# A change to a kernel

A Trainium2 kernel in raw Bass for eight cores. Each change is traced through the code before it is run; then its result is given, and at the end why.

## The inputs

From the reference program:

~~~python
kernel_name = 'mk_seq_postln_d1_jaxref_1024_0634b2'
def setup_inputs(seed: int = 0):
    np.random.seed(seed)
    _w = jnp.asarray
    def _L0_attn_setup():
        import jax, jax.numpy as jnp
        import numpy as np
        B, S, E, H, D = (2, 2048, 1024, 16, 64)
        key = jax.random.key(seed)
        ks = jax.random.split(key, 9)
        sc = 0.02
        return {'x': jax.random.normal(ks[0], (B, S, E), dtype=jnp.float32), 'Wq': jax.random.normal(ks[1], (H, E, D), dtype=jnp.float32) * sc, 'bq': jax.random.normal(ks[2], (H, D), dtype=jnp.float32) * sc, 'Wk': jax.random.normal(ks[3], (H, E, D), dtype=jnp.float32) * sc, 'bk': jax.random.normal(ks[4], (H, D), dtype=jnp.float32) * sc, 'Wv': jax.random.normal(ks[5], (H, E, D), dtype=jnp.float32) * sc, 'bv': jax.random.normal(ks[6], (H, D), dtype=jnp.float32) * sc, 'Wo': jax.random.normal(ks[7], (E, E), dtype=jnp.float32) * sc, 'bo': jax.random.normal(ks[8], (E,), dtype=jnp.float32) * sc}
    _L0_attn_in = _L0_attn_setup()
    def _L0_ffn_setup():
        import jax, jax.numpy as jnp
        import numpy as np
        DIM = 1024
        HIDDEN = 3072
        SCALE = 1.0 / 127.0
        def _dequant(w_int, dtype):
            return w_int.astype(dtype) * jnp.asarray(SCALE, dtype)
        key = jax.random.key(seed)
        k_x, k_g, k_u, k_d = jax.random.split(key, 4)
        x = jax.random.normal(k_x, (4, 2048, DIM), dtype=jnp.float32)
        w_gate = jax.random.randint(k_g, (HIDDEN, DIM), -127, 128, dtype=jnp.int32)
        w_up = jax.random.randint(k_u, (HIDDEN, DIM), -127, 128, dtype=jnp.int32)
        w_down = jax.random.randint(k_d, (DIM, HIDDEN), -127, 128, dtype=jnp.int32)
        return {'x': x, 'w_gate': w_gate, 'w_up': w_up, 'w_down': w_down}
    _L0_ffn_in = _L0_ffn_setup()
    _d = {
        "L0_attn_x": _L0_attn_in["x"],
        "L0_attn_Wq": _L0_attn_in["Wq"],
        "L0_attn_bq": _L0_attn_in["bq"],
        "L0_attn_Wk": _L0_attn_in["Wk"],
        "L0_attn_bk": _L0_attn_in["bk"],
        "L0_attn_Wv": _L0_attn_in["Wv"],
        "L0_attn_bv": _L0_attn_in["bv"],
        "L0_attn_Wo": _L0_attn_in["Wo"],
        "L0_attn_bo": _L0_attn_in["bo"],
        "L0_ffn_w_gate": _L0_ffn_in["w_gate"],
        "L0_ffn_w_up": _L0_ffn_in["w_up"],
        "L0_ffn_w_down": _L0_ffn_in["w_down"],
    }
    _x0 = _d["L0_attn_x"]
    _d["L0_attn_x"] = jax.random.normal(jax.random.fold_in(jax.random.key(seed), 1), (4, 4096, 1024), dtype=_x0.dtype)
    del _x0
    return _d
~~~

## The kernel

This version passes the check below.

~~~python
import numpy as np
import ml_dtypes
from contextlib import ExitStack
import concourse.bass as bass
import concourse.mybir as mybir
from concourse.bass_utils import run_bass_kernel_spmd
F32 = mybir.dt.float32
BF16 = mybir.dt.bfloat16
I32 = mybir.dt.int32
AF = mybir.ActivationFunctionType
ALU = mybir.AluOpType
SEQ, EMB, NHEAD, DHEAD, HID = 4096, 1024, 16, 64, 3072
NPAIR, NEC, NHC = 8, 8, 24
NQ = 2048
NTC = SEQ // 128
SCALE = 0.125
FS2 = 1.0 / (127.0 * 127.0)
EPS = 1e-5
NSLOT = 12
LAG = 3
NY2 = 4
SBUF0 = 16512
KB = 1024
class Plan:
    def __init__(self):
        self.tiles = []
        self.blocks = []
        self.block_tiles = []
        self.units = []
        self.unit_no = {}
        self.pe = []
        self.act = []
        self.dve = []
        self.batches = []
        self.batch_of = {}
        self.masked = {}
        for p in range(NPAIR):
            for t in range(4):
                c = 8 * t
                own = [[(kc, 0, 512)] for kc in range(c + 1)]
                own += [[(c + 1, 0, 448), (c + 7, 448, 64)], [(c + 2, 0, 384), (c + 6, 384, 128)],
                        [(c + 3, 0, 320), (c + 5, 320, 192)], [(c + 4, 0, 256)]]
                first = len(self.tiles)
                for i, pieces in enumerate(own):
                    if i >= c:
                        self.masked[len(self.tiles)] = len(self.masked)
                    self.tiles.append((p, t, pieces, sum(x[2] for x in pieces), i))
                self.blocks.append((p, t))
                self.block_tiles.append(range(first, len(self.tiles)))
        for b, own in enumerate(self.block_tiles):
            for i in range(0, len(own) - 1, 4):
                group = list(own[i:i + 4] if i < len(own) - 5 else own[i:])
                self.batch_of.update(dict.fromkeys(group, len(self.batches)))
                self.batches.append((b, group))
        self._first_units()
        self._attention()
        self._network()
    def _first_units(self):
        for i in range(8):
            self._unit('K', 0, i)
            self._unit('V', 0, 2 * i)
            self._unit('V', 0, 2 * i + 1)
            if i % 2:
                self._unit('Q', 0, i // 2)
            if 1 <= i <= 4:
                self._unit('V', 1, i - 1)
    def _attention(self):
        n = len(self.tiles)
        units = self._beside()
        norms = {}
        sums, parts = [], []
        nxt = 0
        def unit(g, *u):
            if u[0] != 'B':
                while parts:
                    self.dve.append(('B', parts.pop(0)))
            self._unit(*u)
            if u[0] == 'W' and u[2] == 1:
                norms.setdefault(g, []).append(u[1])
        def batch():
            b, group = self.batches[nxt]
            self.pe.append(('PV', nxt))
            if group[-1] == self.block_tiles[b][-1]:
                self.dve.append(('D', b))
                sums.append(b)
        def invert():
            b = sums.pop(0)
            self.pe.append(('U', self._new('B', b)))
            parts.extend((b, i) for i in range(3))
        for g in range(0, n, 2):
            for m in (g, g + 1):
                self.pe.append(('S', m))
                self.act.append(('X', m))
            self.act.extend(('R', qt) for qt in norms.get(g - 2, ()))
            for m in (g - 2, g - 1):
                if m in self.masked:
                    self.dve.append(('M', m))
            if parts:
                self.dve.append(('B', parts.pop(0)))
            self.dve.extend(('N', qt) for qt in norms.get(g - 4, ()))
            if nxt < len(self.batches) and self.batches[nxt][1][-1] <= g + 1 - LAG:
                batch()
                nxt += 1
                continue
            if sums:
                invert()
            for _ in range(3):
                if units and units[0][0] < g + 2:
                    unit(g, *units.pop(0)[1])
        assert not units, units
        for m in (n - 2, n - 1):
            self.dve.append(('M', m))
        self.act.extend(('R', qt) for qt in norms.get(n - 2, ()))
        for m in (n - 4, n - 2):
            self.dve.extend(('N', qt) for qt in norms.get(m, ()))
        while sums:
            invert()
        unit(n, 'W', 8, 0)
        unit(n, 'W', 8, 1)
        unit(n, 'T', 7)
        while nxt < len(self.batches):
            batch()
            nxt += 1
        invert()
        self.dve.extend(('B', x) for x in parts)
    def _beside(self):
        def kq(p):
            return [('K', p, 0), ('K', p, 1), ('Q', p, 0), ('K', p, 2), ('K', p, 3), ('Q', p, 1),
                    ('K', p, 4), ('K', p, 5), ('Q', p, 2), ('K', p, 6), ('K', p, 7), ('Q', p, 3)]
        def v(g, first, last):
            return [('V', g, i) for i in range(first, last)]
        def rows(qts):
            out = []
            for qt in qts:
                out += [('W', qt, 0), ('W', qt, 1)]
                if qt:
                    out.append(('T', qt - 1))
            return out
        beside = [(0, 66, kq(1) + v(1, 4, 10)), (66, 134, v(1, 10, 16) + kq(2)),
                  (134, 202, kq(3) + v(2, 0, 6)), (202, 270, v(2, 6, 12) + kq(4)),
                  (270, 338, v(2, 12, 16) + kq(5) + v(3, 0, 2)), (338, 406, v(3, 2, 8) + kq(6)),
                  (406, 438, v(3, 8, 16)), (438, 474, kq(7)[:9]), (474, 490, kq(7)[9:]),
                  (494, 540, rows(range(8)))]
        out = []
        for first, last, units in beside:
            out += [(first + (last - first) / len(units) * i, u) for i, u in enumerate(units)]
        return out
    def _network(self):
        def waves(*ws):
            for w in ws:
                self.pe.append(('G', w))
                self.act.append(('G', w))
                self.dve.append(('H', w))
        waves(0, 1, 2)
        self.act.append(('R', 8))
        self.dve.append(('N', 8))
        for qt in range(9, 16):
            self._unit('W', qt, 0)
            self._unit('W', qt, 1)
            self.act.append(('R', qt))
            waves(2 * qt - 15)
            self.dve.append(('N', qt))
            self._unit('T', qt - 1)
            waves(2 * qt - 14)
        waves(17)
        self._unit('T', 15)
        waves(18)
        waves(*range(19, 48))
        for half in range(2):
            if half:
                waves(*range(48, 96))
            for qt in range(8 * half, 8 * half + 8):
                self._unit('Y', qt, 0)
                if qt % 8:
                    self.dve.append(('N', 16 + qt - 1))
                self._unit('Y', qt, 1)
                self.act.append(('R', 16 + qt))
            self.dve.append(('N', 16 + qt))
    def _new(self, *unit):
        self.unit_no[unit] = len(self.units)
        self.units.append(unit)
        return self.unit_no[unit]
    def _unit(self, *unit):
        u = self._new(*unit)
        self.pe.append(('U', u))
        self.dve.append(('E', u))
    def done(self, *unit):
        return self.unit_no[unit] + 1
def build():
    nc = bass.Bass("TRN2", target_bir_lowering=False)
    es = ExitStack()
    d = {}
    for name, shape, dt in [
        ('x', (8, 128, NEC, 512), F32), ('xq', (NQ, EMB), F32),
        ('wq', (NPAIR, 128, NEC, 128), F32), ('wk', (NPAIR, 128, NEC, 128), F32),
        ('wv', (4, 128, NEC, 256), F32), ('wo', (128, NPAIR, EMB), F32),
        ('bq', (128, NPAIR), F32), ('bk', (128, NPAIR), F32),
        ('bo', (128, EMB), F32), ('bv', (128, EMB), F32),
        ('wg', (NHC, 128, NEC, 128), I32), ('wu', (NHC, 128, NEC, 128), I32),
        ('wd', (128, NHC, EMB), I32),
        ('mk', (128, 64), BF16), ('ident', (128, 128), BF16),
        ('ones_col', (128, 32), BF16), ('pick', (128, 128), BF16),
    ]:
        d[name] = nc.dram_tensor(name, list(shape), dt, kind="ExternalInput").ap()
    y = nc.dram_tensor('y', [NQ, EMB], F32, kind="ExternalOutput").ap()
    es.enter_context(nc.sbuf_tensor('arena', [128, 207 * KB], mybir.dt.uint8))
    def place(name, kb, shape, dt):
        return nc.alloc_sbuf_tensor_at(name, list(shape), dt, offset=SBUF0 + int(kb * KB))
    o_allT = place('o_allT', 0, [128, NPAIR, NQ], BF16)
    x1T = place('x1T', 0, [128, NEC, NQ], BF16)
    xT = place('xT', 32, [128, NEC, SEQ], BF16)
    x1 = place('x1', 32, [128, 16, EMB], BF16)
    y2 = place('y2', 64, [128, NY2, EMB], F32)
    wgb = place('wgb', 80, [128, 4, NEC, 128], BF16)
    wub = place('wub', 88, [128, 4, NEC, 128], BF16)
    V2 = place('V2', 96, [128, 2, NTC, 256], BF16)
    wo_sb = place('wo_sb', 96, [128, NPAIR, EMB], BF16)
    hT = place('hT', 96, [128, NHC, 1024], BF16)
    K2T = place('K2T', 128, [128, 2, SEQ], BF16)
    y1 = place('y1', 128, [128, 2, EMB], F32)
    Q2T = place('Q2T', 144, [128, 2, NQ], BF16)
    wd_sb = place('wd_sb', 144, [128, NHC, EMB], BF16)
    wq_sb = place('wq_sb', 152, [128, 2, NEC, 128], BF16)
    wk_sb = place('wk_sb', 156, [128, 2, NEC, 128], BF16)
    wv_sb = place('wv_sb', 160, [128, 2, NEC, 256], BF16)
    xq_sb = place('xq_sb', 160, [128, 2, EMB], F32)
    PT = place('PT', 168, [128, NSLOT, 2, 512], BF16)
    o_sb = place('o_sb', 192, [128, 512], F32)
    rb_sb = place('rb_sb', 194, [128, 512], F32)
    den_sb = place('den_sb', 196, [128, 512], BF16)
    zeros = place('zeros', 197, [128, 512], BF16)
    bv_sb = place('bv_sb', 198, [128, EMB], F32)
    gs = place('gs', 198, [128, 2, 512], BF16)
    bo_sb = place('bo_sb', 202, [128, EMB], F32)
    pick_sb = place('pick_sb', 206, [128, 128], BF16)
    ident = place('ident_sb', 206.25, [128, 128], BF16)
    mask_sb = place('mask_sb', 206.5, [128, 64], BF16)
    onescol = place('onescol', 206.625, [128, 32], BF16)
    bq_sb = place('bq_sb', 206.6875, [128, NPAIR], F32)
    bk_sb = place('bk_sb', 206.71875, [128, NPAIR], F32)
    eps_sb = place('eps_sb', 206.75, [128, 1], F32)
    st = place('st', 206.78125, [128, 2, 2, 6], F32)
    mv = place('mv', 206.875, [128, 2, 2], F32)
    ln_sb = place('ln_sb', 206.90625, [128, 2, 1], F32)
    rs = place('rs', 206.9375, [128, 2, 1], F32)
    ps_s = [es.enter_context(nc.psum_tensor(f'ps_s{i}', [128, 2, 512], F32)) for i in range(2)]
    ps_u = [es.enter_context(nc.psum_tensor(f'ps_u{i}', [128, 512], F32)) for i in range(2)]
    ps_o = es.enter_context(nc.psum_tensor('ps_o', [128, 512], F32))
    ps_den = es.enter_context(nc.psum_tensor('ps_den', [128, 512], F32))
    def own(ec, qt):
        return xT[:, ec, qt * 1024:(qt + 1) * 1024].rearrange("p (c k) -> p c k", k=128)[:, :, 0:64]
    def hslot(hc):
        return (hc + 8) % NHC
    plan = Plan()
    ntile = len(plan.tiles)
    def sem(name):
        return es.enter_context(nc.semaphore(name))
    sem_const = sem('sem_const')
    sem_bo = sem('sem_bo')
    sem_zero = sem('sem_zero')
    sem_xin = [sem(f'sem_xin{i}') for i in range(8)]
    sem_wk = [sem(f'sem_wk{i}') for i in range(2)]
    sem_wq = [sem(f'sem_wq{i}') for i in range(2)]
    sem_wv = [sem(f'sem_wv{i}') for i in range(2)]
    sem_wo = sem('sem_wo')
    sem_wgu = [sem(f'sem_wgu{i}') for i in range(4)]
    sem_wd = sem('sem_wd')
    sem_xq = [sem(f'sem_xq{i}') for i in range(2)]
    sem_unit = sem('sem_unit')
    sem_ev = sem('sem_ev')
    sem_s = sem('sem_s')
    sem_exp = sem('sem_exp')
    sem_mask = sem('sem_mask')
    sem_pv = sem('sem_pv')
    sem_den = sem('sem_den')
    sem_o = sem('sem_o')
    sem_rb = sem('sem_rb')
    sem_on = sem('sem_on')
    sem_xqb = sem('sem_xqb')
    sem_bn = sem('sem_bn')
    sem_mv = sem('sem_mv')
    sem_ln = sem('sem_ln')
    sem_rs = sem('sem_rs')
    sem_n = sem('sem_n')
    sem_g = sem('sem_g')
    sem_u = sem('sem_u')
    sem_silu = sem('sem_silu')
    sem_h = sem('sem_h')
    sem_y = [sem(f'sem_y{i}') for i in range(NY2)]
    consts = [('bq', bq_sb), ('bk', bk_sb), ('bv', bv_sb), ('mk', mask_sb), ('pick', pick_sb),
              ('ones_col', onescol), ('ident', ident)]
    with nc.Block() as block:
        @block.sync
        def _(sp):
            for name, dst in consts:
                sp.dma_start(dst[:], d[name]).then_inc(sem_const, 16)
            sp.wait_ge(sem_xin[7], 16)
            sp.dma_start(bo_sb[:], d['bo']).then_inc(sem_bo, 16)
            for qt in range(16):
                if qt < 2:
                    sp.wait_ge(sem_unit, plan.done('V', 3, 15))
                else:
                    sp.wait_ge(sem_ev, plan.done('W', qt - 2, 1))
                sp.dma_start(xq_sb[:, qt % 2], d['xq'][qt * 128:(qt + 1) * 128]).then_inc(
                    sem_xq[qt % 2], 16)
            for j in range(16):
                sp.wait_ge(sem_n, 16 + j + 1)
                sp.dma_start(y[j * 128:(j + 1) * 128], y2[:, j % NY2]).then_inc(sem_y[j % NY2], 16)
            for i in range(NY2):
                sp.wait_ge(sem_y[i], 16 * (16 // NY2))
        @block.gpsimd
        def _(pool):
            def load_qk(p):
                if p >= 2:
                    pool.wait_ge(sem_unit, plan.done('K', p - 2, 7))
                    pool.wait_ge(sem_unit, plan.done('Q', p - 2, 3))
                pool.dma_start(wk_sb[:, p % 2], d['wk'][p]).then_inc(sem_wk[p % 2], 16)
                pool.dma_start(wq_sb[:, p % 2], d['wq'][p]).then_inc(sem_wq[p % 2], 16)
            def load_v(g):
                if g >= 2:
                    pool.wait_ge(sem_unit, plan.done('V', g - 2, 15))
                pool.dma_start(wv_sb[:, g % 2], d['wv'][g]).then_inc(sem_wv[g % 2], 16)
            def load_x(b):
                pool.dma_start(xT[:, :, b * 512:(b + 1) * 512], d['x'][b]).then_inc(sem_xin[b], 16)
            def add_bias(qt):
                pool.wait_ge(sem_xq[qt % 2], 16 * (qt // 2 + 1))
                pool.tensor_add(xq_sb[:, qt % 2], xq_sb[:, qt % 2], bo_sb[:]).then_inc(sem_xqb, 1)
            def load_gu(i):
                if i >= 4:
                    pool.wait_ge(sem_u, 2 * (i - 3))
                hc = i % NHC
                pool.dma_start(wgb[:, i % 4], d['wg'][hc]).then_inc(sem_wgu[i % 4], 16)
                pool.dma_start(wub[:, i % 4], d['wu'][hc]).then_inc(sem_wgu[i % 4], 16)
            pool.memset(zeros[:], 0.0).then_inc(sem_zero, 1)
            pool.memset(eps_sb[:], EPS).then_inc(sem_zero, 1)
            pool.dma_start(wk_sb[:, 0], d['wk'][0]).then_inc(sem_wk[0], 16)
            load_x(0)
            load_v(0)
            load_x(1)
            load_v(1)
            pool.dma_start(wq_sb[:, 0], d['wq'][0]).then_inc(sem_wq[0], 16)
            for b in range(2, 8):
                load_x(b)
            load_qk(1)
            load_v(2)
            load_qk(2)
            load_qk(3)
            load_v(3)
            for p in range(4, NPAIR):
                load_qk(p)
            pool.wait_ge(sem_pv, plan.batch_of[plan.block_tiles[4 * 5 + 3][-1]] + 1)
            pool.dma_start(wo_sb[:], d['wo']).then_inc(sem_wo, 16)
            pool.wait_ge(sem_bo, 16)
            add_bias(0)
            add_bias(1)
            pool.wait_ge(sem_unit, plan.done('K', 7, 7))
            pool.wait_ge(sem_unit, plan.done('Q', 7, 3))
            for i in range(4):
                load_gu(i)
            for qt in range(2, 10):
                add_bias(qt)
            for qt in range(10, 16):
                load_gu(qt - 6)
                add_bias(qt)
            pool.wait_ge(sem_pv, len(plan.batches))
            pool.wait_ge(sem_n, 16)
            for c in range(6):
                pool.dma_start(wd_sb[:, 4 * c:4 * c + 4],
                               d['wd'][:, 4 * c:4 * c + 4]).then_inc(sem_wd, 16)
                load_gu(10 + c)
            for i in range(16, 2 * NHC):
                load_gu(i)
        @block.tensor
        def _(pe):
            def project(unit, ps):
                kind, a, i = unit
                if kind == 'K':
                    pe.wait_ge(sem_wk[a % 2], 16 * (a // 2 + 1))
                    if a == 0:
                        pe.wait_ge(sem_xin[i], 16)
                    for ec in range(NEC):
                        inst = pe.matmul(ps[:], wk_sb[:, a % 2, ec, :],
                                         xT[:, ec, i * 512:(i + 1) * 512],
                                         start=(ec == 0), stop=(ec == NEC - 1))
                elif kind == 'Q':
                    pe.wait_ge(sem_wq[a % 2], 16 * (a // 2 + 1))
                    for ec in range(NEC):
                        inst = pe.matmul(ps[:].rearrange("p (c k) -> p c k", k=64),
                                         wq_sb[:, a % 2, ec, :], own(ec, i),
                                         start=(ec == 0), stop=(ec == NEC - 1))
                else:
                    pe.wait_ge(sem_wv[a % 2], 16 * (a // 2 + 1))
                    for h in range(2):
                        c = 2 * i + h
                        for ec in range(NEC):
                            inst = pe.matmul(ps[:, h * 256:(h + 1) * 256],
                                             xT[:, ec, c * 128:(c + 1) * 128],
                                             wv_sb[:, a % 2, ec, :],
                                             start=(ec == 0), stop=(ec == NEC - 1))
                return inst
            def rows_out(unit, ps):
                _, qt, half = unit
                pe.wait_ge(sem_wo, 16)
                pe.wait_ge(sem_on, 4 * 7 + qt // 4 + 1)
                for hdc in range(NPAIR):
                    inst = pe.matmul(ps[:], o_allT[:, hdc, qt * 128:(qt + 1) * 128],
                                     wo_sb[:, hdc, half * 512:(half + 1) * 512],
                                     start=(hdc == 0), stop=(hdc == NPAIR - 1))
                return inst
            def transposed(qt, ps):
                pe.wait_ge(sem_n, qt + 1)
                out = ps[:].bitcast(BF16).rearrange("p (e k) -> p e k", k=128)
                for ec in range(NEC):
                    inst = pe.transpose(out[:, ec, :], x1[:, qt, ec * 128:(ec + 1) * 128], ident[:])
                return inst
            def down(unit, ps):
                _, qt, half = unit
                if qt % 8 == 0 and half == 0:
                    pe.wait_ge(sem_h, 48 * (qt // 8 + 1))
                    pe.wait_ge(sem_wd, 16 * 6)
                for hc in range(NHC):
                    inst = pe.matmul(ps[:], hT[:, hslot(hc), (qt % 8) * 128:(qt % 8 + 1) * 128],
                                     wd_sb[:, hc, half * 512:(half + 1) * 512],
                                     start=(hc == 0), stop=(hc == NHC - 1))
                return inst
            def scores(g):
                p, t, pieces, _, place = plan.tiles[g]
                if place == 0:
                    pe.wait_ge(sem_ev, plan.done('K', p, 2 * t + 1))
                    pe.wait_ge(sem_ev, plan.done('Q', p, t))
                if g >= 2:
                    pe.wait_ge(sem_exp, g - 1)
                for kc, c0, n in pieces:
                    for h in range(2):
                        r = slice(64 * h, 64 * h + 64)
                        inst = pe.matmul(ps_s[g % 2][:, h, c0:c0 + n],
                                         K2T[r, p % 2, kc * 128:(kc + 1) * 128],
                                         Q2T[r, p % 2, (t + 1) * 512 - n:(t + 1) * 512],
                                         start=True, stop=True, tile_position=(64 * h, 0))
                inst.then_inc(sem_s, 1)
            def products(n):
                b, group = plan.batches[n]
                p, t = plan.blocks[b]
                last = plan.block_tiles[b][-1]
                if plan.tiles[group[0]][4] == 0:
                    pe.wait_ge(sem_ev, plan.done('V', p // 2, 4 * t + 3))
                    if b:
                        pe.wait_ge(sem_o, b)
                        pe.wait_ge(sem_den, b)
                for g in group:
                    if g in plan.masked:
                        pe.wait_ge(sem_mask, plan.masked[g] + 1)
                    else:
                        pe.wait_ge(sem_exp, g + 1)
                    for kc, c0, n in plan.tiles[g][2]:
                        for h in range(2):
                            v0 = (p % 2) * 128 + 64 * h
                            pe.matmul(ps_o[64 * h:64 * h + 64, 512 - n:512],
                                      V2[:, (p // 2) % 2, kc, v0:v0 + 64],
                                      PT[:, g % NSLOT, h, c0:c0 + n],
                                      start=(kc == 0), stop=(g == last),
                                      tile_position=(0, 64 * h), skip_group_check=True)
                for g in group:
                    place = plan.tiles[g][4]
                    for kc, c0, n in plan.tiles[g][2]:
                        for h in range(2):
                            r = 64 * h + 32 * (place % 2)
                            inst = pe.matmul(ps_den[r:r + 32, 512 - n:512], onescol[:],
                                             PT[:, g % NSLOT, h, c0:c0 + n],
                                             start=(place < 2 and n == 512), stop=(g == last),
                                             tile_position=(0, r), skip_group_check=True)
                    if t == 0 and place == 0:
                        for h in range(2):
                            r = 64 * h + 32
                            inst = pe.matmul(ps_den[r:r + 32, :], onescol[:], zeros[:],
                                             start=True, stop=False,
                                             tile_position=(0, r), skip_group_check=True)
                inst.then_inc(sem_pv, 1)
            def wave(w):
                i, half = w // 2, w % 2
                bank, hc = ps_s[w % 2], i % NHC
                q1 = (w // 48) * 1024 + half * 512
                if w < 2:
                    pe.wait_ge(sem_exp, ntile - 1 + w)
                if half == 0:
                    pe.wait_ge(sem_wgu[i % 4], 32 * (i // 4 + 1))
                if hc == 0:
                    pe.wait_ge(sem_ev, plan.done('T', q1 // 128 + 3))
                if w >= 2:
                    pe.wait_ge(sem_silu, w - 1)
                for ec in range(NEC):
                    inst = pe.matmul(bank[:, 0, :], wgb[:, i % 4, ec, :], x1T[:, ec, q1:q1 + 512],
                                     start=(ec == 0), stop=(ec == NEC - 1))
                inst.then_inc(sem_g, 1)
                if w >= 2:
                    pe.wait_ge(sem_h, w - 1)
                for ec in range(NEC):
                    inst = pe.matmul(bank[:, 1, :], wub[:, i % 4, ec, :], x1T[:, ec, q1:q1 + 512],
                                     start=(ec == 0), stop=(ec == NEC - 1))
                inst.then_inc(sem_u, 1)
            pe.wait_ge(sem_const, 16 * len(consts))
            pe.wait_ge(sem_zero, 2)
            for what, no in plan.pe:
                if what == 'U':
                    unit, ps = plan.units[no], ps_u[no % 2]
                    if no >= 2:
                        pe.wait_ge(sem_ev, no - 1)
                    if unit[0] == 'B':
                        pe.wait_ge(sem_den, unit[1] + 1)
                        inst = pe.matmul(ps[:], pick_sb[:], den_sb[:], start=True, stop=True)
                    elif unit[0] == 'W':
                        inst = rows_out(unit, ps)
                    elif unit[0] == 'T':
                        inst = transposed(unit[1], ps)
                    elif unit[0] == 'Y':
                        inst = down(unit, ps)
                    else:
                        inst = project(unit, ps)
                    inst.then_inc(sem_unit, 1)
                elif what == 'S':
                    scores(no)
                elif what == 'PV':
                    products(no)
                else:
                    wave(no)
        @block.scalar
        def _(act):
            act.wait_ge(sem_zero, 2)
            for what, no in plan.act:
                if what == 'X':
                    cols = plan.tiles[no][3]
                    act.wait_ge(sem_s, no + 1)
                    if no >= NSLOT:
                        act.wait_ge(sem_pv, plan.batch_of[no - NSLOT] + 1)
                    act.activation(PT[:, no % NSLOT, :, 0:cols], ps_s[no % 2][:, :, 0:cols], AF.Exp,
                                   scale=SCALE).then_inc(sem_exp, 1)
                elif what == 'R':
                    act.wait_ge(sem_mv, no + 1)
                    act.activation(ln_sb[:, no % 2], mv[:, no % 2, 1:2], AF.Ln,
                                   bias=eps_sb[:]).then_inc(sem_ln, 1)
                    act.wait_ge(sem_ln, no + 1)
                    act.activation(rs[:, no % 2], ln_sb[:, no % 2], AF.Exp,
                                   scale=-0.5).then_inc(sem_rs, 1)
                else:
                    act.wait_ge(sem_g, no + 1)
                    if no >= 2:
                        act.wait_ge(sem_h, no - 1)
                    act.activation(gs[:, no % 2], ps_s[no % 2][:, 0, :], AF.Silu,
                                   scale=1.0 / 127.0).then_inc(sem_silu, 1)
        @block.vector
        def _(dve):
            def project(unit, ps):
                kind, a, i = unit
                if kind == 'K':
                    dve.tensor_scalar(K2T[:, a % 2, i * 512:(i + 1) * 512], ps[:],
                                      bk_sb[:, a:a + 1], None, ALU.add).then_inc(sem_ev, 1)
                elif kind == 'Q':
                    dve.tensor_scalar(Q2T[:, a % 2, i * 512:(i + 1) * 512], ps[:],
                                      bq_sb[:, a:a + 1], None, ALU.add).then_inc(sem_ev, 1)
                else:
                    bias = bv_sb[:, a * 256:(a + 1) * 256].unsqueeze(1)
                    dve.tensor_add(V2[:, a % 2, 2 * i:2 * i + 2, :],
                                   ps[:].rearrange("p (c f) -> p c f", c=2),
                                   bias.broadcast_to([128, 2, 256])).then_inc(sem_ev, 1)
            def normalised(b, part):
                p, t = plan.blocks[b]
                no = plan.unit_no['B', b]
                if part < 2:
                    cols = slice(part * 256, part * 256 + 256)
                    if part == 0:
                        dve.wait_ge(sem_unit, no + 1)
                        if b:
                            dve.wait_ge(sem_on, b)
                    inst = dve.reciprocal(rb_sb[:, cols], ps_u[no % 2][:, cols])
                    inst.then_inc(sem_rb if part == 0 else sem_ev, 1)
                else:
                    dve.wait_ge(sem_rb, b + 1)
                    dve.wait_ge(sem_ev, no + 1)
                    dve.wait_ge(sem_o, b + 1)
                    dve.tensor_mul(o_allT[:, p, t * 512:(t + 1) * 512], o_sb[:],
                                   rb_sb[:]).then_inc(sem_on, 1)
            def statistics(row, half, norm):
                dve.bn_stats(st[:, norm % 2, half, :], row).then_inc(sem_bn, 1)
                if half == 1:
                    dve.wait_ge(sem_bn, 2 * norm + 2)
                    dve.bn_aggr(mv[:, norm % 2, :], st[:, norm % 2]).then_inc(sem_mv, 1)
            def rows_out(unit, ps, no):
                _, qt, half = unit
                cols = slice(half * 512, (half + 1) * 512)
                if half == 0:
                    dve.wait_ge(sem_xqb, qt + 1)
                    if qt >= 2:
                        dve.wait_ge(sem_n, qt - 1)
                dve.tensor_add(y1[:, qt % 2, cols], ps[:], xq_sb[:, qt % 2, cols]).then_inc(sem_ev, 1)
                dve.wait_ge(sem_ev, no + 1)
                statistics(y1[:, qt % 2, cols], half, qt)
            def down(unit, ps, no):
                _, qt, half = unit
                cols = slice(half * 512, (half + 1) * 512)
                if half == 0 and qt >= NY2:
                    dve.wait_ge(sem_y[qt % NY2], 16 * (qt // NY2))
                dve.scalar_tensor_tensor(y2[:, qt % NY2, cols], ps[:], FS2, x1[:, qt, cols],
                                         ALU.mult, ALU.add).then_inc(sem_ev, 1)
                dve.wait_ge(sem_ev, no + 1)
                statistics(y2[:, qt % NY2, cols], half, 16 + qt)
            dve.wait_ge(sem_const, 16 * len(consts))
            for what, no in plan.dve:
                if what == 'E':
                    unit, ps = plan.units[no], ps_u[no % 2]
                    dve.wait_ge(sem_unit, no + 1)
                    if unit[0] == 'W':
                        rows_out(unit, ps, no)
                    elif unit[0] == 'T':
                        qt = unit[1]
                        dve.tensor_copy(x1T[:, :, qt * 128:(qt + 1) * 128],
                                        ps[:].bitcast(BF16).rearrange("p (e k) -> p e k", k=128)
                                        ).then_inc(sem_ev, 1)
                    elif unit[0] == 'Y':
                        down(unit, ps, no)
                    else:
                        project(unit, ps)
                elif what == 'M':
                    dve.wait_ge(sem_exp, no + 1)
                    for kc, c0, n in plan.tiles[no][2]:
                        part = PT[:, no % NSLOT, :, c0:c0 + 64]
                        inst = dve.tensor_mul(part, part,
                                              mask_sb[:].unsqueeze(1).broadcast_to([128, 2, 64]))
                    inst.then_inc(sem_mask, 1)
                elif what == 'D':
                    done = plan.batch_of[plan.block_tiles[no][-1]] + 1
                    dve.wait_ge(sem_pv, done)
                    if no:
                        dve.wait_ge(sem_unit, plan.done('B', no - 1))
                        dve.wait_ge(sem_on, no)
                    dve.tensor_copy(den_sb[:], ps_den[:]).then_inc(sem_den, 1)
                    dve.tensor_copy(o_sb[:], ps_o[:]).then_inc(sem_o, 1)
                elif what == 'B':
                    normalised(*no)
                elif what == 'N':
                    dve.wait_ge(sem_rs, no + 1)
                    if no < 16:
                        src, dst = y1[:, no % 2], x1[:, no]
                    else:
                        src = dst = y2[:, (no - 16) % NY2]
                    dve.tensor_scalar(dst, src, mv[:, no % 2, 0:1], rs[:, no % 2],
                                      ALU.subtract, ALU.mult).then_inc(sem_n, 1)
                else:
                    q0 = (no % 2) * 512
                    dve.wait_ge(sem_u, no + 1)
                    dve.wait_ge(sem_silu, no + 1)
                    if no == 48:
                        dve.wait_ge(sem_unit, plan.done('Y', 7, 1))
                    dve.tensor_mul(hT[:, hslot((no // 2) % NHC), q0:q0 + 512], ps_s[no % 2][:, 1, :],
                                   gs[:, no % 2]).then_inc(sem_h, 1)
    es.close()
    return nc
def _prep_shared(inp):
    bf = ml_dtypes.bfloat16
    Wq = np.asarray(inp['L0_attn_Wq'], np.float32)
    Wk = np.asarray(inp['L0_attn_Wk'], np.float32)
    Wv = np.asarray(inp['L0_attn_Wv'], np.float32)
    Wo = np.asarray(inp['L0_attn_Wo'], np.float32)
    bq = np.asarray(inp['L0_attn_bq'], np.float32)
    bk = np.asarray(inp['L0_attn_bk'], np.float32)
    bv = np.asarray(inp['L0_attn_bv'], np.float32)
    bo = np.asarray(inp['L0_attn_bo'], np.float32)
    wg = np.asarray(inp['L0_ffn_w_gate'], np.int32)
    wu = np.asarray(inp['L0_ffn_w_up'], np.int32)
    wd = np.asarray(inp['L0_ffn_w_down'], np.int32)
    def qk_tiles(W):
        fm = np.ascontiguousarray(np.transpose(W, (1, 0, 2)).reshape(EMB, EMB))
        out = np.empty((NPAIR, 128, NEC, 128), np.float32)
        for p in range(NPAIR):
            blk = fm[:, 128 * p:128 * (p + 1)]
            out[p] = blk.reshape(NEC, 128, 128).transpose(1, 0, 2)
        return np.ascontiguousarray(out)
    sh = {}
    sh['wq'] = qk_tiles(Wq)
    sh['wk'] = qk_tiles(Wk)
    vfm = np.transpose(Wv, (1, 0, 2)).reshape(EMB, EMB)
    v1 = vfm.reshape(NEC, 128, EMB).transpose(1, 0, 2)
    sh['wv'] = np.ascontiguousarray(
        v1.reshape(128, NEC, 4, 256).transpose(2, 0, 1, 3))
    sh['wo'] = np.ascontiguousarray(Wo.reshape(NPAIR, 128, EMB).transpose(1, 0, 2))
    sh['bq'] = np.ascontiguousarray(bq.reshape(NPAIR, 128).T)
    sh['bk'] = np.ascontiguousarray(bk.reshape(NPAIR, 128).T)
    sh['bo'] = np.ascontiguousarray(np.broadcast_to(bo.reshape(1, EMB), (128, EMB)))
    sh['bv'] = np.ascontiguousarray(np.broadcast_to(bv.reshape(1, EMB), (128, EMB)))
    sh['wg'] = np.ascontiguousarray(
        wg.reshape(NHC, 128, NEC, 128).transpose(0, 3, 2, 1))
    sh['wu'] = np.ascontiguousarray(
        wu.reshape(NHC, 128, NEC, 128).transpose(0, 3, 2, 1))
    sh['wd'] = np.ascontiguousarray(wd.T.reshape(NHC, 128, EMB).transpose(1, 0, 2))
    sh['ones_col'] = np.ones((128, 32), bf)
    pick = np.zeros((128, 128), bf)
    pick[0:64:32, 0:64] = 1
    pick[64:128:32, 64:128] = 1
    sh['pick'] = pick
    sh['ident'] = np.eye(128, dtype=bf)
    return sh
def own_rows(r):
    return np.concatenate([np.arange(128 * c + 64 * r, 128 * c + 64 * r + 64) for c in range(NTC)])
def _key_order(r):
    own = np.arange(64 * r, 64 * r + 64)
    return np.concatenate([own, (own + 64) % 128])
def _mask(r):
    keys, rows = _key_order(r), np.arange(64 * r, 64 * r + 64)
    return np.ascontiguousarray((keys[:, None] <= rows[None, :]).astype(ml_dtypes.bfloat16))
def kernel(**inputs):
    inp = {k: np.asarray(v) for k, v in inputs.items()}
    x = np.asarray(inp['L0_attn_x'], np.float32)
    sh = _prep_shared(inp)
    in_maps = []
    for c in range(8):
        s, r = c // 2, c % 2
        order = np.concatenate([128 * k + _key_order(r) for k in range(NTC)])
        m = dict(sh)
        m['x'] = np.ascontiguousarray(
            x[s][order].reshape(8, 512, NEC, 128).transpose(0, 3, 2, 1))
        m['xq'] = np.ascontiguousarray(x[s][own_rows(r)])
        m['mk'] = _mask(r)
        in_maps.append(m)
    nc = build()
    res = run_bass_kernel_spmd(nc, in_maps, core_ids=list(range(8)))
    out = np.empty((4, SEQ, EMB), np.float32)
    for c in range(8):
        out[c // 2, own_rows(c % 2)] = np.asarray(res.results[c]['y'])
    return out
~~~

## The check

Each version is built for the chip and then run in the instruction-level simulator with its race detector on. The run must end, and the outputs must be finite and agree with the reference within bounds. A version can fail by a data race, a semaphore race, a deadlock, NaN or inf, wrong values, a read of memory that it has not written, or a refusal by the build. The simulator fills memory that was never written with NaN and refuses most reads of bytes that still belong to an earlier tile. The race detector takes semaphore waits and drains, with what follows from them, as order. Queue order serves between TensorE's matmuls and transposes, except in the row-tile case below; on another engine it does not order a compute instruction's write after an earlier compute instruction's read, whatever the distance. It also counts as data races, when nothing orders them, two engines on one PSUM bank and 32-partition quadrant, reads included; two matmuls from different row tiles of one tiling mode into one bank and quadrant; and two Pool instructions in which different Q7 cores both read or both write the same 16 partitions, the cores being counted from each operand's start partition. A wait on an engine's compute instruction covers its earlier compute instructions. Most reads of SBUF or PSUM bytes last written under another tensor's name are refused, padding included.

## Change 1, to the kernel above

~~~diff
--- before.py
+++ after.py
@@ -17,6 +17,7 @@
 FS2 = 1.0 / (127.0 * 127.0)
 EPS = 1e-5
 NSLOT = 12
+DIAG = 1.5
 LAG = 3
 NY2 = 4
 SBUF0 = 16512
@@ -52,6 +53,8 @@
                 group = list(own[i:i + 4] if i < len(own) - 5 else own[i:])
                 self.batch_of.update(dict.fromkeys(group, len(self.batches)))
                 self.batches.append((b, group))
+        self.waves = [(i, half) for half in range(2) for i in range(4)]
+        self.waves += [(i, half) for i in range(4, 2 * NHC) for half in range(2)]
         self._first_units()
         self._attention()
         self._network()
@@ -68,61 +71,79 @@
         n = len(self.tiles)
         units = self._beside()
         norms = {}
-        sums, parts = [], []
+        sums = []
+        todo = []
         nxt = 0
-        def unit(g, *u):
-            if u[0] != 'B':
-                while parts:
-                    self.dve.append(('B', parts.pop(0)))
-            self._unit(*u)
-            if u[0] == 'W' and u[2] == 1:
-                norms.setdefault(g, []).append(u[1])
-        def batch():
+        def emptied(no):
+            while any(x[1] == no or x[0] == 'B' and self.unit_no['B', x[1][0]] == no for x in todo):
+                self.dve.append(todo.pop(0))
+        def fill(*u):
+            no = self._new(*u)
+            if no >= 2:
+                emptied(no - 2)
+            self.pe.append(('U', no))
+            if u[0] == 'B':
+                todo.extend(('B', (u[1], i)) for i in range(3))
+            else:
+                todo.append(('E', no))
+        def batch(g):
             b, group = self.batches[nxt]
             self.pe.append(('PV', nxt))
             if group[-1] == self.block_tiles[b][-1]:
+                if b and ('B', (b - 1, 2)) in todo:
+                    i = todo.index(('B', (b - 1, 2))) + 1
+                    self.dve.extend(todo[:i])
+                    del todo[:i]
                 self.dve.append(('D', b))
-                sums.append(b)
-        def invert():
-            b = sums.pop(0)
-            self.pe.append(('U', self._new('B', b)))
-            parts.extend((b, i) for i in range(3))
+                sums.append((g, b))
+        def later(g):
+            while todo:
+                what, x = todo.pop(0)
+                self.dve.append((what, x))
+                if what == 'B':
+                    break
+                if self.units[x][0] == 'W' and self.units[x][2] == 1:
+                    norms.setdefault(g, []).append(self.units[x][1])
         for g in range(0, n, 2):
             for m in (g, g + 1):
+                p, t, _, _, place = self.tiles[m]
+                if place == 0:
+                    emptied(self.unit_no['K', p, 2 * t + 1])
+                    emptied(self.unit_no['Q', p, t])
                 self.pe.append(('S', m))
                 self.act.append(('X', m))
             self.act.extend(('R', qt) for qt in norms.get(g - 2, ()))
             for m in (g - 2, g - 1):
                 if m in self.masked:
                     self.dve.append(('M', m))
-            if parts:
-                self.dve.append(('B', parts.pop(0)))
+            later(g)
             self.dve.extend(('N', qt) for qt in norms.get(g - 4, ()))
             if nxt < len(self.batches) and self.batches[nxt][1][-1] <= g + 1 - LAG:
-                batch()
+                batch(g)
                 nxt += 1
                 continue
-            if sums:
-                invert()
-            for _ in range(3):
+            for _ in range(2):
                 if units and units[0][0] < g + 2:
-                    unit(g, *units.pop(0)[1])
+                    fill(*units.pop(0)[1])
+            if sums and sums[0][0] <= g - 2:
+                fill('B', sums.pop(0)[1])
         assert not units, units
         for m in (n - 2, n - 1):
             self.dve.append(('M', m))
-        self.act.extend(('R', qt) for qt in norms.get(n - 2, ()))
-        for m in (n - 4, n - 2):
-            self.dve.extend(('N', qt) for qt in norms.get(m, ()))
-        while sums:
-            invert()
-        unit(n, 'W', 8, 0)
-        unit(n, 'W', 8, 1)
-        unit(n, 'T', 7)
+        assert not sums and not any(g >= n - 4 for g in norms)
+        while todo:
+            later(n)
+        for u in (('W', 4, 0), ('W', 4, 1)):
+            fill(*u)
+            later(n)
         while nxt < len(self.batches):
-            batch()
+            batch(n)
             nxt += 1
-        invert()
-        self.dve.extend(('B', x) for x in parts)
+        self._waves(0)
+        fill('B', sums[0][1])
+        self.dve.extend(todo)
+        self.act.append(('R', 4))
+        self.dve.append(('N', 4))
     def _beside(self):
         def kq(p):
             return [('K', p, 0), ('K', p, 1), ('Q', p, 0), ('K', p, 2), ('K', p, 3), ('Q', p, 1),
@@ -140,35 +161,41 @@
                   (134, 202, kq(3) + v(2, 0, 6)), (202, 270, v(2, 6, 12) + kq(4)),
                   (270, 338, v(2, 12, 16) + kq(5) + v(3, 0, 2)), (338, 406, v(3, 2, 8) + kq(6)),
                   (406, 438, v(3, 8, 16)), (438, 474, kq(7)[:9]), (474, 490, kq(7)[9:]),
-                  (494, 540, rows(range(8)))]
+                  (492, 536, rows(range(4)) + [('T', 3)])]
         out = []
         for first, last, units in beside:
-            out += [(first + (last - first) / len(units) * i, u) for i, u in enumerate(units)]
+            at = [0.0]
+            for g in range(first, last):
+                at.append(at[-1] + (DIAG if g in self.masked else 1))
+            for i, u in enumerate(units):
+                out.append((first + max(j for j, x in enumerate(at) if x <= at[-1] * i / len(units)), u))
         return out
+    def _waves(self, *ws):
+        for w in ws:
+            self.pe.append(('G', w))
+            self.act.append(('G', w))
+            self.dve.append(('H', w))
     def _network(self):
-        def waves(*ws):
-            for w in ws:
-                self.pe.append(('G', w))
-                self.act.append(('G', w))
-                self.dve.append(('H', w))
-        waves(0, 1, 2)
-        self.act.append(('R', 8))
-        self.dve.append(('N', 8))
-        for qt in range(9, 16):
+        w = 1
+        for qt in range(5, 16):
+            if qt > 6:
+                self._unit('T', qt - 2)
             self._unit('W', qt, 0)
             self._unit('W', qt, 1)
             self.act.append(('R', qt))
-            waves(2 * qt - 15)
-            self.dve.append(('N', qt))
-            self._unit('T', qt - 1)
-            waves(2 * qt - 14)
-        waves(17)
+            if qt > 5:
+                self.dve.append(('N', qt - 1))
+            if qt != 8:
+                self._waves(w)
+                w += 1
+        self.dve.append(('N', 15))
+        self._waves(w)
+        self._unit('T', 14)
         self._unit('T', 15)
-        waves(18)
-        waves(*range(19, 48))
+        self._waves(*range(w + 1, 48))
         for half in range(2):
             if half:
-                waves(*range(48, 96))
+                self._waves(*range(48, 96))
             for qt in range(8 * half, 8 * half + 8):
                 self._unit('Y', qt, 0)
                 if qt % 8:
@@ -327,7 +354,7 @@
                 pool.tensor_add(xq_sb[:, qt % 2], xq_sb[:, qt % 2], bo_sb[:]).then_inc(sem_xqb, 1)
             def load_gu(i):
                 if i >= 4:
-                    pool.wait_ge(sem_u, 2 * (i - 3))
+                    pool.wait_ge(sem_u, plan.waves.index((i - 4, 1)) + 1)
                 hc = i % NHC
                 pool.dma_start(wgb[:, i % 4], d['wg'][hc]).then_inc(sem_wgu[i % 4], 16)
                 pool.dma_start(wub[:, i % 4], d['wu'][hc]).then_inc(sem_wgu[i % 4], 16)
@@ -357,11 +384,15 @@
             pool.wait_ge(sem_unit, plan.done('Q', 7, 3))
             for i in range(4):
                 load_gu(i)
-            for qt in range(2, 10):
+            for qt in range(2, 9):
                 add_bias(qt)
-            for qt in range(10, 16):
-                load_gu(qt - 6)
+            for i in range(4, 8):
+                add_bias(i + 5)
+                load_gu(i)
+            for qt in range(13, 16):
                 add_bias(qt)
+            load_gu(8)
+            load_gu(9)
             pool.wait_ge(sem_pv, len(plan.batches))
             pool.wait_ge(sem_n, 16)
             for c in range(6):
@@ -477,9 +508,9 @@
                                              tile_position=(0, r), skip_group_check=True)
                 inst.then_inc(sem_pv, 1)
             def wave(w):
-                i, half = w // 2, w % 2
+                i, half = plan.waves[w]
                 bank, hc = ps_s[w % 2], i % NHC
-                q1 = (w // 48) * 1024 + half * 512
+                q1 = (i // NHC) * 1024 + half * 512
                 if w < 2:
                     pe.wait_ge(sem_exp, ntile - 1 + w)
                 if half == 0:
@@ -645,12 +676,13 @@
                     dve.tensor_scalar(dst, src, mv[:, no % 2, 0:1], rs[:, no % 2],
                                       ALU.subtract, ALU.mult).then_inc(sem_n, 1)
                 else:
-                    q0 = (no % 2) * 512
+                    i, half = plan.waves[no]
+                    q0 = half * 512
                     dve.wait_ge(sem_u, no + 1)
                     dve.wait_ge(sem_silu, no + 1)
                     if no == 48:
                         dve.wait_ge(sem_unit, plan.done('Y', 7, 1))
-                    dve.tensor_mul(hT[:, hslot((no // 2) % NHC), q0:q0 + 512], ps_s[no % 2][:, 1, :],
+                    dve.tensor_mul(hT[:, hslot(i % NHC), q0:q0 + 512], ps_s[no % 2][:, 1, :],
                                    gs[:, no % 2]).then_inc(sem_h, 1)
     es.close()
     return nc
~~~

### Trace

1. The hunks in order:
 - `DIAG = 1.5` is a build-time weight for pacing.
 - `self.waves` orders the gate/up waves as (i, half): 0-3 are (0..3, 0), 4-7 are (0..3, 1), then pairs from i=4. It reaches `wgb`, `wub`, `x1T`, `hT`, `ps_s`.
 - `_attention` gets a `todo` list of DVE evictions, `fill`, `emptied`, `later`, and a delayed 'B' unit. It touches `ps_u`, `sem_ev`, `sem_on`, `sem_rb`. Its tail now issues W4, the last batches, wave 0, the last B, R4 and N4.
 - `_beside` paces by `DIAG` and ends in `rows(range(4)) + [('T', 3)]`.
 - `_network` starts at W5 with a new order of W, T, N and waves.
 - The Pool queue interleaves `add_bias` and `load_gu` differently, with the wait on `sem_u` from `plan.waves.index`.
 - `wave` and the 'H' branch take i and half from `plan.waves`.

2. Tile numbers. A pair has 5+13+21+29 = 68 tiles, so n = 544. Pair 7 has blocks at 476-480, 481-493, 494-514 and 515-543. Block 28 is batched at g=482, block 29's last batch (489-493) at g=496, block 30's (510-514) at g=516. 'B' follows at the first non-batch g at least 2 later: 484, 498, 518.

3. Does pacing place the row units legally? Masked tiles in 492..535 are 492, 493 and 510-514, so `at[-1]` = 44 + 3.5 = 47.5 and the step is 3.958. Due tiles are W0.0 492, W0.1 494, W1.0 498, W1.1 502, T0 506, W2.0 510, W2.1 513, T1 516, W3.0 520, W3.1 524, T2 528, T3 532. W0.0 waits `sem_on` >= 29, which B28 (filled at 484, its three parts popped at 486, 488, 490) supplies. Closed.

4. `emptied` moves evictions without recording `norms`. Can a W(qt,1) be lost that way? At 498 W1.0 and B29 fill; at 500 `later` pops E(W1.0) and part 0; at 502 part 1, then W1.1 fills with no-2 = W1.0, already gone; at 504 part 2; at 506 E(W1.1) with norms recorded. At 514 W2.1 fills and 516 evicts it. At 518 T1 and B30 fill; 520 pops E(T1) and part 0; 522 part 1 and W3.0 fills; 524 part 2; 526 E(W3.0) and W3.1 fills; 528 records the norm of 3, R3 at 530, N3 at 532, T3 at 534 after the batch at 532. No norm is lost, and the assertion on g >= n-4 = 540 holds.

5. Is `sem_ev` still in unit order? `fill` appends to `todo` in unit order, and `emptied`, `later` and the block in `batch` all pop a prefix. Part 1 of 'B' carries the `sem_ev` increment of its unit, ahead of any later E. So `sem_ev >= no + 1` keeps its meaning. D for block b waits `sem_on >= b`, and the prefix through ('B', (b-1, 2)) is flushed before it. Closed.

6. Scores of a new block wait for K and Q evictions; `emptied(self.unit_no['K', p, 2 * t + 1])` puts them on the DVE list before anything later. The K and Q units exist by then: those of pair 7 are due in 438-490, while its blocks 0 and 1 at 476 and 481 need only the first six units, all due before 474. Closed.

7. The attention tail. W4.0 and W4.1 wait `sem_on` >= 28+1+1 = 30, met by B29. Their evictions follow through `later(n)`. The remaining batches run, then wave 0 = (0, 0): `sem_exp` >= 543, `sem_ev` >= done('T', 3), and T3 was issued before it. B31 comes next, and its parts, R4 and N4 follow. W5 waits `sem_on` >= 30 as well, W8 waits 31, W12 waits 32 from B31. Closed.

8. Pool versus PE for a cycle. `load_gu(4)` waits `plan.waves.index((0, 1)) + 1` = 5, so wave 4 must finish. Wave 4 follows W9 on the PE, whose eviction needs `sem_xqb` >= 10, given by `add_bias(9)` ahead of `load_gu(4)`. Wave 5 follows W10 and `add_bias(10)` precedes `load_gu(5)`; likewise 11 with 6 and 12 with 7. `load_gu(8)` waits 10 waves, after all biases. No cycle.

9. Which T units exist, and where? `rows(range(4))` emits T after W for qt 1, 2, 3, so T0, T1, T2; `[('T', 3)]` adds T3. The attention tail fills only `(('W', 4, 0), ('W', 4, 1))` and the last 'B' unit, no T. In `_network`, `for qt in range(5, 16)` emits `if qt > 6: self._unit('T', qt - 2)`:
 - qt=5: none.
 - qt=6: 6 > 6 is false, none.
 - qt=7: T5.
 - qt=8: T6; qt=9: T7; and on to qt=15: T13.
 Then T14 and T15. That gives 0-3, 5-15. T4 appears nowhere. Fifteen units of kind T rather than sixteen.

10. Could another instruction write `x1T[:, :, 512:640]`? The only writer of `x1T` is the DVE copy in the 'T' branch, `x1T[:, :, qt * 128:(qt + 1) * 128]`, so those columns need qt=4. N4 writes row tile 4 of `x1`, not `x1T`. No semaphore misses T4: `unit_no` is dense, and the waves look up only `plan.done('T', q1 // 128 + 3)`, i.e. T3, T7, T11, T15. The build therefore has no KeyError and nothing hangs.

11. Who reads the gap? Wave counter: w=1 at qt=5, 2 at qt=6, 3 at qt=7, none at qt=8, 4 at qt=9. Waves 0-3 have half 0 and read `x1T[:, ec, 0:512]`, all from T0-T3. Wave 4 = (0, 1) has q1 = 512, waits for T7, and its first matmul reads `x1T[:, ec, 512:1024]`, which includes 512:640.

12. What lies in those bytes? `o_allT` and `x1T` are both placed at 0 KB with shape [128, 8, 2048] BF16. Column range 512:640 of each chunk was last written as `o_allT` by block t=1's `tensor_mul` in every pair. So the values are finite, but they were last written under another tensor's name, and the check refuses such a read.

13. The remaining places. Waves 5-7 and later half-1 waves of the first hidden pass would read the same gap. hT slot writes of waves 0-11 land at 112-124 KB, above `wo_sb` (96-112) and after the last PV read of V2. `y1` (128-136 KB) is hslots 16-19, i.e. hc 8-11, first written at wave 16, after T15, which waits `sem_n` >= 16. T evictions over `o_allT` come after W of the same rows on the PE. N5 precedes T5, N6 precedes T6. Nothing earlier fails.

14. Forecast. The list of transposes skips row tile 4, so wave 4 reads 128 columns of `x1T` that still hold `o_allT`. This is certain on every schedule. Were it tolerated, rows 512-639 of each core would come out wrong, but the refused read comes first. No race, hang or build refusal was found before it.

Verdict before the run: it reads memory that it has not written, or goes out of bounds (chance of passing: 3 in 100).

### Result

The version read memory that it had not written, or went out of bounds.

~~~text
RuntimeError: Attempt to read data for sbuf tensor x1T_44 (id: 8) accessed memory that's potentially conflicting with
  - o_allT_43 (line 235, 
~~~

## Trying a fix

Steps 9 to 12 found it: `x1T_44` (id 8) is the tensor wave 4 reads, and `o_allT_43` the other tenant of the bytes left by the missing T4. The message is cut after "line 235,". The slip is `if qt > 6:`, whose bound must admit row tile 4.

~~~diff
--- before.py
+++ after.py
@@ -179,5 +179,5 @@
         w = 1
         for qt in range(5, 16):
-            if qt > 6:
+            if qt > 5:
                 self._unit('T', qt - 2)
             self._unit('W', qt, 0)
~~~

At qt=6 T4 is issued after W4 has read its columns of `o_allT` and after N4 is listed, so sixteen transposes precede their readers. The added unit shifts `ps_u` parity, but unit numbers and `sem_ev` counts stay dense. T4 waits `sem_n` >= 5, which R4 and N4 supply without needing T4, so no cycle appears. A race hidden behind the refused read remains the main risk. Chance of passing: 90 in 100.

The patched version passed the check.

The pass confirms that the shifted bound cures the fault: row tile 4 is now transposed before the first half-1 wave, and no race or hang lay behind the refused read in the simulator; the patched version was not run on a chip. No order is added beyond the missing unit, and the rest of the change stays. The printed lines show no other row tile left out.

## Why change 1 failed

The check's own rule decides: most reads of SBUF or PSUM bytes last written under another tensor's name are refused, and wave 4's matmul read of `x1T` is one of them. Before the change every row tile was transposed: T0 to T6 from `rows(range(8))`, then T7, then T8 to T15. A chip would be harmed too: the code would feed attention output into the gate and up products for local rows 512 to 639, giving wrong values (not run).

The trace in hindsight. The forecast was right. Step 9 decided it by listing the transposes trip by trip and finding "T4 appears nowhere"; steps 10 to 12 added the sole writer, the first reading wave and the old owner of the bytes. The recount agrees: 544 tiles, 12 row units spaced 47.5/12, a `sem_u` wait of 5 for `load_gu(4)`, hT slots 8 to 13 for waves 0 to 11. The pass of the patched version bears out the verdicts of steps 5, 7 and 8 on counts, the tail and cycles, with T4 added. The wrong rows of step 14 stay not run.

To carry over. When a change splits a unit list between a prologue, a tail and a loop with a shifted index, write out every index each part emits and check that each tile read later is written before that read, especially where a wait names only the last tile and the buffer reuses another tensor's bytes.
